# A change to a kernel

A Trainium2 kernel in raw Bass. Each change is traced through the code before it is run; then its result is given, and at the end why.

## The inputs

From the reference program:

~~~python
kernel_name = 'mk_decoder_preln_d2_seqx_r8_d6f03a'
~~~

The reference program's inputs, by name, type and shape:

~~~text
x: float32 [32, 56, 128]
ctx_1024: float32 [32, 1500, 128]
L0_attn_Wq: float32 [128, 128]
L0_attn_Wk: float32 [128, 128]
L0_attn_Wv: float32 [128, 128]
L0_attn_rel_table: float32 [255, 16]
L0_attn_gamma: float32 [128]
L0_attn_beta: float32 [128]
L0_xattn_Wq: float32 [128, 1024]
L0_xattn_bq: float32 [1024]
L0_xattn_Wk: float32 [128, 1024]
L0_xattn_bk: float32 [1024]
L0_xattn_Wv: float32 [128, 1024]
L0_xattn_bv: float32 [1024]
L0_xattn_Wo: float32 [1024, 128]
L0_xattn_bo: float32 [128]
L0_ffn_Wg: float32 [128, 8]
L0_ffn_W1: float32 [8, 128, 512]
L0_ffn_b1: float32 [8, 512]
L0_ffn_W2: float32 [8, 512, 128]
L0_ffn_b2: float32 [8, 128]
L1_attn_k1: float32 [16, 128]
L1_attn_k2: float32 [16, 128]
L1_attn_k3: float32 [16, 128]
L1_attn_a1: float32 [16, 64, 1]
L1_attn_a2: float32 [16, 64, 1]
L1_attn_b1: float32 [16, 64, 1]
L1_attn_b2: float32 [16, 64, 1]
L1_attn_c: float32 [16, 64, 1]
L1_attn_value_weight: float32 [16, 128, 64]
L1_attn_output_weight: float32 [16, 128, 64]
L1_xattn_Wq: float32 [128, 128]
L1_xattn_Wk: float32 [128, 128]
L1_xattn_Wv: float32 [128, 128]
L1_xattn_Wo: float32 [128, 128]
L1_ffn_shared_gate: float32 [256, 128]
L1_ffn_shared_up: float32 [256, 128]
L1_ffn_shared_down: float32 [128, 256]
L1_ffn_gate_w: float32 [8, 128, 256]
L1_ffn_up_w: float32 [8, 128, 256]
L1_ffn_down_w: float32 [8, 256, 128]
L1_ffn_router_w: float32 [8, 128]
L1_ffn_routing_bias: float32 [8]
~~~

## The kernel

This version passes the check below. Parts that the changes do not touch are left out, as marked.

~~~python
import numpy as np
import concourse.bass as bass
from contextlib import ExitStack
from concourse import mybir
ALU = mybir.AluOpType
ACT = mybir.ActivationFunctionType
F32 = mybir.dt.float32
BF16 = mybir.dt.bfloat16
F16 = mybir.dt.float16
AX = mybir.AxisListType.X
B, S, D, H = 32, 56, 128, 16
NT = 16
TP = NT * 128
# ... lines 14 to 20 left out
    def wait_ge(self, sem, n):
        if self.had.get(id(sem), 0) < n:
            self.had[id(sem)] = n
            self.e.wait_ge(sem, n)
class Signal:
    def __init__(self, sem, base, step):
        self.sem, self.base, self.step = sem, base, step
    def __call__(self, n):
        return self.sem, self.base + self.step * n
class Stage:
    def __init__(self, **parts):
        self.parts = parts
    def run(self, engine, e, w):
        if engine in self.parts:
            self.parts[engine](e, w)
def decoder(nc, a, out):
    with ExitStack() as ctx:
# ... lines 38 to 40 left out
        def signal(name, total, step=1):
            if name not in sems:
                sems[name] = [ctx.enter_context(nc.semaphore(name)), 0]
            s = Signal(sems[name][0], sems[name][1], step)
            sems[name][1] += total * step
            return s
        ps = ctx.enter_context(nc.psum_tensor("ps", [128, 8, 512], F32))
        XR = sb("XR", [128, NT, D])
        ident = sb("ident", [128, 128])
        XT = [sb("XT0", [128, TP]), sb("XT1", [128, TP])]
# ... lines 51 to 57 left out
        def mem(n, dt=F32):
            w = n if dt == F32 else (n + 1) // 2
            place["used"] += w
            assert place["used"] <= ARENA_WORDS, place["used"]
            o = place["used"] - w if place["low"] else ARENA_WORDS - place["used"]
            v = ARENA[:, o:o + w]
            return v if dt == F32 else v.bitcast(dt)
# ... lines 65 to 86 left out
        def ln_turn(e, w, k, t, bk, free):
            n = 16 * k + t
            w.wait_ge(*id_in(1))
            if free[bk]:
                w.wait_ge(*free[bk])
            w.wait_ge(*ln_x(n + 1))
            e.transpose(ps[:, bk, 0:128], xn[:, n % 4, :], ident[:, :]).then_inc(ln_t.sem, 1)
            free[bk] = ln_out(n + 1)
        def ln_copy(e, w, k, t, bk):
            n = 16 * k + t
            w.wait_ge(*ln_t(n + 1))
            e.copy(XT[k % 2][:, 128 * t:128 * t + 128], ps[:, bk, 0:128]).then_inc(ln_out.sem, 1)
        def final_dve(e, w, k, t):
            ln_stats(e, w, k, t)
            if t:
# ... lines 102 to 117 stand in the diff
            w.wait_ge(*xr_zero(1))
            for h in range(2):
                e.dma_start(XR[64 * h:64 * h + S, :, :], xv[h]).then_inc(x_in.sem, 16)
            e.dma_start(ident[:, :], a["c_ident"]).then_inc(id_in.sem, 16)
        def first_pool(e, w):
            e.memset(XR[:, :, :], 0.0).then_inc(xr_zero.sem, 1)
# ... lines 124 to 136 left out
        def l0_attn():
# ... lines 138 to 152 left out
            xT = XT[0]
# ... lines 154 to 175 left out
            def load(e, w):
# ... lines 177 to 187 left out
            def prep_pool(e, w):
                e.memset(bT[0:112, :, :], 0.0).then_inc(bias_zero.sem, 1)
            def pe(e, w):
                def scores(t):
# ... lines 192 to 196 left out
                    for r in range(2):
                        rows = slice(64 * r, 64 * r + 64)
# ... lines 199 to 399 left out
        def l0_xattn():
# ... lines 401 to 438 left out
            def prep_pool(e, w):
                e.memset(one1[0:1, :], 1.0).then_inc(one_set.sem, 1)
                e.memset(E, 0.0).then_inc(pad_zero.sem, 1)
# ... lines 442 to 446 left out
            def pe(e, w):
# ... lines 448 to 471 left out
                def scores(t):
# ... lines 473 to 478 left out
                    for c in range(8):
                        for b in range(2):
                            for r in range(2):
                                rows = slice(64 * r, 64 * r + 64)
# ... lines 483 to 486 left out
                def turn(t):
                    w.wait_ge(*divided(t + 1))
                    for g in range(2):
                        w.wait_ge(*free[T_BANK + g])
                        for k in range(4):
                            m = e.transpose(ps[:, T_BANK + g, 128 * k:128 * k + 128],
                                            E[:, t % 3, 4 * g + k].rearrange("p r k -> p (r k)"), ident[:, :])
                        m.then_inc(turned.sem, 1)
                        free[T_BANK + g] = p_cp(2 * t + g + 1)
# ... lines 496 to 628 left out
            def pool(e, w):
                w.wait_ge(*xb_cp(1))
                for t in range(NT):
                    e.tensor_tensor(XR[:, t, :], XR[:, t, :], xb, ALU.add).then_inc(added.sem, 1)
                for t in range(NT + 1):
                    if t < NT:
# ... lines 635 to 637 left out
                        e.tensor_tensor(Ei, Ei, rc[:, i].rearrange("p c r -> p (c r)").unsqueeze(2).broadcast_to([128, 16, 56]),
                                        ALU.mult).then_inc(divided.sem, 1)
                    if t >= 1:
# ... lines 641 to 809 stand in the diff
            def prep_pool(e, w):
                e.memset(oneb, 1.0).then_inc(ones_set.sem, 1)
            def prep_dve(e, w):
                w.wait_ge(*f0_in(len(loads)))
# ... lines 814 to 864 stand in the diff
                e.tensor_tensor(G, L, b8(t2), ALU.subtract).then_inc(gates.sem, 1)
                w.wait_ge(*gate_exp(1))
                e.tensor_reduce(t2, G, AX, ALU.add).then_inc(gates.sem, 1)
                w.wait_ge(*gates(3))
# ... lines 869 to 880 stand in the diff
                w.wait_ge(*kept(4))
                e.tensor_tensor(K1, K1, K2, ALU.add).then_inc(kept.sem, 1)
                e.tensor_tensor(t8, M1, M2, ALU.add).then_inc(weigh.sem, 1)
                w.wait_ge(*weigh(1))
                e.tensor_tensor(t8, t8, G, ALU.mult).then_inc(weigh.sem, 1)
                w.wait_ge(*weigh(2))
                e.tensor_reduce(t3, t8, AX, ALU.add).then_inc(weigh.sem, 1)
                w.wait_ge(*weigh(3))
                e.tensor_scalar(t3, t3, 1e-9, None, ALU.add).then_inc(weigh.sem, 1)
# ... lines 890 to 915 stand in the diff
            ow = mem(1024).rearrange("p (c n) -> p c n", c=8)
            k3 = mem(48)
            tri = mem(128)
# ... lines 919 to 921 left out
            A_, C_, ar, ai = (spare[:, i] for i in range(4))
# ... lines 923 to 928 left out
            xT = XT[1]
            p = "L1_attn_"
            loads = [(vw, a[p + "value_weight"]), (ow, a[p + "output_weight"]), (k3, a[p + "k123"]),
                     (tri, a["c_tri"]), (nv, a["c_n"])]
            row = lambda n: a[p + n].rearrange("(o n) -> o n", o=1).broadcast_to([128, 1024])
            a1_in, a2_in = signal("a1_in", len(loads), 16), signal("a2_in", 5, 16)
            angle, sine, total = signal("angle", 10), signal("sine", 2), signal("total", 4)
# ... lines 936 to 942 left out
            h16 = lambda v: v.rearrange("p (h k) -> p h k", h=16)
            wide = lambda v: v.unsqueeze(2).broadcast_to([128, 16, 64])
            def load(e, w):
# ... lines 946 to 956 stand in the diff
                if r > 1:
                    return
                if part == 0:
                    w.wait_ge(*a1_in(len(loads)))
                    w.wait_ge(*a2_in(3 + 2 * r))
                    e.scalar_tensor_tensor(ar, A_, nv, ar, ALU.mult, ALU.add).then_inc(angle.sem, 1)
                    w.wait_ge(*angle(5 * r + 1))
                    e.tensor_scalar(ai, ar, 1.0 / TWO_PI, 12582912.0, ALU.mult, ALU.add).then_inc(angle.sem, 1)
# ... lines 965 to 978 left out
            def chore_act(e, w, i):
# ... lines 980 to 984 left out
            def pe(e, w):
# ... lines 986 to 1008 left out
                def turn(t):
                    w.wait_ge(*o_add(t + 1))
                    for hf in range(2):
                        if free[5 + hf]:
                            w.wait_ge(*free[5 + hf])
                        for c in range(4):
                            k = 4 * hf + c
                            m = e.transpose(ps[:, 5 + hf, 128 * c:128 * c + 128], O[:, t % 2, 128 * k:128 * k + 128], ident[:, :])
                        m.then_inc(turned.sem, 1)
                        free[5 + hf] = o_cp(2 * t + hf + 1)
# ... lines 1019 to 1114 left out
            def pool(e, w):
                between = stages[4].parts["between"]
                for t in range(NT + 3):
                    stages[4].parts["early_pool"](e, w, t, ("total",))
                    u = t - 1
                    if 0 <= u < NT:
# ... lines 1121 to 1124 left out
                        e.tensor_tensor(h16(O2), h16(Vs[:, u % 3]), wide(z[:, u % 3, 16:32]), ALU.mult).then_inc(o2_mul.sem, 1)
                        w.wait_ge(*o_mul(u + 1))
                        w.wait_ge(*o2_mul(u + 1))
                        e.tensor_tensor(O[:, u % 2], O[:, u % 2], O2, ALU.add).then_inc(o_add.sem, 1)
# ... lines 1129 to 1131 left out
                        between.append(ln_inv(64 + t - 3 + 1))
                    if t < 4:
                        stages[4].parts["chore_pool"](e, w, t)
# ... lines 1135 to 1141 stand in the diff
            hm = mem(2)
            cos, sin = mem(SK), mem(SK)
            cq, sq = mem(64), mem(64)
# ... lines 1145 to 1168 left out
            Y = mem(128)
            YT = mem(2 * 128).rearrange("p (i n) -> p i n", i=2)
            xT = XT[0]
            p = "L1_xattn_"
            loads = [(wq, a[p + "WqT"]), (wqr, a[p + "WqRT"]), (wk, a[p + "WkT"]), (wv, a[p + "WvT"]), (wo, a[p + "WoT"]),
# ... lines 1174 to 1248 left out
            def order():
# ... lines 1250 to 1334 left out
            def sp_step(e, w, step):
                kind, b = step[:2]
                if kind == "query" and b in (0, 3):
# ... lines 1338 to 1344 left out
                    D = QD[:, :, sl]
# ... lines 1346 to 1353 left out
                elif kind == "stack":
# ... lines 1355 to 1357 left out
                    D = KD[b % 2]
# ... lines 1359 to 1367 left out
            def sp(e, w):
                for r in (48, 112):
                    dst, src = ones(KSb, r)
                    e.dma_start(dst, src).then_inc(c2_in.sem, 16)
                pace = None
                for step in order():
                    if step[0] == "score":
                        pace = scored(2 * (NK * step[1] + step[2]) + 2)
                    elif step[0] in ("write", "stack", "fetch") and pace:
                        w.wait_ge(*pace)
                    sp_step(e, w, step)
# ... lines 1379 to 1566 left out
            def dve(e, w):
                w.wait_ge(*c1_in(len(loads)))
                for step in order():
                    dve_step(e, w, step)
# ... lines 1571 to 1573 left out
            def act_step(e, w, step):
# ... lines 1575 to 1597 left out
                elif kind == "score":
# ... lines 1599 to 1602 left out
                    for h in range(2):
                        w.wait_ge(*scored(2 * n + h + 1))
                        e.activation(Pb[0:KT, n % NP_, 448 * h:448 * h + 448], ps[0:KT, b1[h], 0:448], ACT.Exp,
                                     bias=0.0, scale=1.0).then_inc(exped.sem, 1)
# ... lines 1607 to 1684 left out
            return Stage(load=load, chore_pool=chore_pool, between=between, early_sp=early_sp, early_pe=early_pe, early_dve=early_dve,
                         early_act=early_act, early_pool=early_pool, sp=sp, pe=pe, dve=dve, act=act, pool=pool,
                         end=lambda: [ln_t(96), ln_x(96), ln_out(96), ln_inv(96), joined(NT)])
        def l1_ffn():
            wr, rb = mem(8), mem(8)
            wg = mem(9 * 256).rearrange("p (e f) -> p e f", e=9)
# ... lines 1691 to 1700 stand in the diff
                     (rb, a[p + "routing_bias"].rearrange("(o n) -> o n", o=1).broadcast_to([128, 8])),
                     (wg[:, 0:8], a[p + "gate_w"].rearrange("e d f -> d e f")),
                     (wu[:, 0:8], a[p + "up_w"].rearrange("e d f -> d e f")),
                     (wg[:, 8], a[p + "shared_gateT"]), (wu[:, 8], a[p + "shared_upT"]),
# ... lines 1705 to 1762 stand in the diff
                    for mark in stages[k - 1].parts["end"]():
                        w.wait_ge(*mark)
                if k == 5:
                    s.run("load" if engine == "sp" else "prep_" + engine, e, w)
                elif k + 1 < 5 and engine != "dve":
                    stages[k + 1].run("load" if engine == "sp" else "prep_" + engine, e, w)
                s.run(engine, e, w)
        def on_sync(e):
            w = Waits(e)
            first_sp(e, w)
            stages[0].run("load", e, w)
# ... lines 1774 to 1783 stand in the diff
            program("pe", e, w)
        def on_vector(e):
            w = Waits(e)
# ... lines 1787 to 1833 left out
def kernel(**inputs):
# ... lines 1835 to 1842 left out
    for n in ("Wq", "Wk", "Wv", "rel_table", "gamma", "beta"):
        d["L0_attn_" + n] = g["L0_attn_" + n]
    for n in ("Wq", "Wk", "Wv", "Wo", "bo"):
# ... lines 1846 to 1853 stand in the diff
    d["L1_attn_k123"] = _np.concatenate([g["L1_attn_k1"], g["L1_attn_k2"], g["L1_attn_k3"]], 0).T
    for n in ("a1", "a2", "b1", "b2", "c"):
        d["L1_attn_" + n] = g["L1_attn_" + n].reshape(1024)
    row = _np.arange(128)
    row = 16 * (row % 8) + 8 * (row // 32 % 2) + 4 * (row // 64) + row // 8 % 4
    for n in ("Wv", "Wo"):
        d["L1_xattn_" + n + "T"] = g["L1_xattn_" + n].T
    for n in ("Wq", "Wk"):
        d["L1_xattn_" + n + "T"] = g["L1_xattn_" + n][row].T
# ... lines 1863 to 1879 left out
~~~

## The check

Each version is built for the chip and then run in the instruction-level simulator with its race detector on. The run must end, and the outputs must be finite and agree with the reference within bounds. A version can fail by a data race, a semaphore race, a deadlock, NaN or inf, wrong values, a read of memory that it has not written, or a refusal by the build. The simulator fills memory that was never written with NaN and refuses most reads of bytes that still belong to an earlier tile.

## Change 1, to the kernel above

~~~diff
--- before.py
+++ after.py
@@ -102,16 +102,16 @@
                 ln_scale(e, w, k, t - 1)
             if t == NT - 1:
                 ln_scale(e, w, k, t)
-        def final_pe(e, w, k, t, free):
+        def final_pe(e, w, k, t, free, banks=(7, 7)):
             if t:
-                ln_turn(e, w, k, t - 1, 7, free)
+                ln_turn(e, w, k, t - 1, banks[(t - 1) % 2], free)
             if t == NT - 1:
-                ln_turn(e, w, k, t, 7, free)
-        def final_act(e, w, k, t):
+                ln_turn(e, w, k, t, banks[t % 2], free)
+        def final_act(e, w, k, t, banks=(7, 7)):
             if t:
-                ln_copy(e, w, k, t - 1, 7)
+                ln_copy(e, w, k, t - 1, banks[(t - 1) % 2])
             if t == NT - 1:
-                ln_copy(e, w, k, t, 7)
+                ln_copy(e, w, k, t, banks[t % 2])
         free = [None] * 8
         def first_sp(e, w):
             xv = a["x"].rearrange("(t h) s d -> h s t d", h=2)
@@ -641,169 +641,277 @@
                         ln_power(e, w, 2, t - 1)
             return Stage(load=load, prep_pool=prep_pool, prep_dve=prep_dve, pe=pe, dve=dve, act=act, pool=pool,
                          end=lambda: [ln_t(48), ln_x(48), ln_out(48), ln_inv(48)])
-        def top2(e, w, L, M, t1, t8, L2, rev, best, key):
+        def one_hot(e, w, cur, M, t1, t8, rev, best, c):
             b8 = lambda v: v.unsqueeze(2).broadcast_to([128, NT, 8])
-            r8 = rev.unsqueeze(1).broadcast_to([128, NT, 8])
-            cur, c = L, key
-            for k in range(2):
-                e.tensor_reduce(t1, cur, AX, ALU.max).then_inc(best.sem, 1)
-                w.wait_ge(*best(c + 1))
-                e.tensor_tensor(t8, cur, b8(t1), ALU.is_equal).then_inc(best.sem, 1)
-                w.wait_ge(*best(c + 2))
-                e.tensor_tensor(t8, t8, r8, ALU.mult).then_inc(best.sem, 1)
-                w.wait_ge(*best(c + 3))
-                e.tensor_reduce(t1, t8, AX, ALU.max).then_inc(best.sem, 1)
-                w.wait_ge(*best(c + 4))
-                e.tensor_tensor(M[k], t8, b8(t1), ALU.is_equal).then_inc(best.sem, 1)
-                w.wait_ge(*best(c + 5))
-                c += 5
-                if k == 0:
-                    e.tensor_scalar(t8, M[0], -3e38, None, ALU.mult).then_inc(best.sem, 1)
-                    w.wait_ge(*best(c + 1))
-                    e.tensor_tensor(L2, t8, L, ALU.add).then_inc(best.sem, 1)
-                    w.wait_ge(*best(c + 2))
-                    cur, c = L2, c + 2
+            e.tensor_reduce(t1, cur, AX, ALU.max).then_inc(best.sem, 1)
+            w.wait_ge(*best(c + 1))
+            e.tensor_tensor(t8, cur, b8(t1), ALU.is_equal).then_inc(best.sem, 1)
+            w.wait_ge(*best(c + 2))
+            e.tensor_tensor(t8, t8, rev.unsqueeze(1).broadcast_to([128, NT, 8]), ALU.mult).then_inc(best.sem, 1)
+            w.wait_ge(*best(c + 3))
+            e.tensor_reduce(t1, t8, AX, ALU.max).then_inc(best.sem, 1)
+            w.wait_ge(*best(c + 4))
+            e.tensor_tensor(M, t8, b8(t1), ALU.is_equal).then_inc(best.sem, 1)
+            w.wait_ge(*best(c + 5))
+        def top1(e, w, L, M, t1, t8, L2, rev, best):
+            one_hot(e, w, L, M, t1, t8, rev, best, 0)
+            e.tensor_scalar(t8, M, -3e38, None, ALU.mult).then_inc(best.sem, 1)
+            w.wait_ge(*best(6))
+            e.tensor_tensor(L2, t8, L, ALU.add).then_inc(best.sem, 1)
+            w.wait_ge(*best(7))
         def small8(n):
             return [mem(NT * 8).rearrange("p (t e) -> p t e", t=NT) for _ in range(n)]
-        def experts(xT, ne, nchunk, up, down, hT, W, bias, gate, sg, weighted, chore, hidden_zero):
-            jobs = [(x, n) for n in range(4) for x in range(ne)]
+        WD = nc.dram_tensor("token_weights", [2, 8, TP], F32, kind="Internal").ap()
+        NY = 8
+        def experts(xT, order, nchunk, up, down, bias, gate, W, final, due, mid_pe, mid_dve, chores):
+            ne = len(order)
+            K = 4 * ne
+            lead = ne - 8
             per = nchunk * (2 if gate else 1)
-            up_mm, gated = signal("up_mm", len(jobs) * per), signal("gated", len(jobs) * nchunk)
-            hidden, down_mm = signal("hidden", len(jobs) * nchunk if gate else 0), signal("down_mm", len(jobs))
-            summed = signal("ffn_sum", len(jobs) * 4)
+            hT = mem(2 * nchunk * 448).rearrange("p (i c n) -> p i c n", i=2, c=nchunk)
+            Y = mem(NY * 448).rearrange("p (i n) -> p i n", i=NY)
+            acc = mem(2 * 512).rearrange("p (i n) -> p i n", i=2)
+            wT = mem(128)
+            sg = mem(2 * 448).rearrange("p (i n) -> p i n", i=2) if gate else None
+            WB = mem(8 * 512).rearrange("p (x n) -> p x n", x=8)
+            wd = WD[1 if gate else 0]
+            up_mm, gated = signal("up_mm", K * per), signal("gated", K * nchunk)
+            hidden, down_mm = signal("hidden", K * nchunk if gate else 0), signal("down_mm", K)
+            y_cp, scaled, summed = signal("y_cp", K), signal("scaled", K), signal("ffn_sum", K - 4)
+            acc_zero, acc_turn, acc_add = signal("acc_zero", 1), signal("acc_turn", 16), signal("acc_add", 16)
+            weighed, w_turn, w_cp, wd_out = signal("weighed", 1), signal("w_turn", 1), signal("w_cp", 1), signal("wd_out", 1, 16)
+            wb_in = [signal("wb_in%d" % g, 4, 16) for g in range(4)]
+            real = lambda v: v.rearrange("p (b s) -> p b s", b=8)[:, :, 0:56]
+            dense = lambda v: v.rearrange("p (b s) -> p b s", b=8)
+            def used(j):
+                n, i = divmod(j, ne)
+                return summed(n * (ne - 1) + i) if i else scaled(j + 1)
+            def turn_weights(e, w):
+                w.wait_ge(*weighed(1))
+                w.wait_ge(*free[6])
+                e.transpose(ps[:, 6, 0:128], W, ident[:, :]).then_inc(w_turn.sem, 1)
+                free[6] = w_cp(1)
+            def copy_weights(e, w):
+                w.wait_ge(*w_turn(1))
+                e.tensor_copy(wT, ps[:, 6, 0:128]).then_inc(w_cp.sem, 1)
+            def sp(e, w):
+                w.wait_ge(*w_cp(1))
+                e.dma_start(wd.rearrange("x (t p) -> (x t) p", t=NT), wT).then_inc(wd_out.sem, 16)
+                w.wait_ge(*wd_out(1))
+                for n in range(4):
+                    for g in range(4):
+                        if n:
+                            w.wait_ge(*scaled((n - 1) * ne + lead + 2 * g + 2))
+                        e.dma_start(WB[:, 2 * g:2 * g + 2, :], wd[2 * g:2 * g + 2, 512 * n:512 * n + 512]
+                                    .unsqueeze(0).broadcast_to([128, 2, 512])).then_inc(wb_in[g].sem, 16)
+                    if n == 1 and final:
+                        stages[3].parts["load_rest"](e, w)
+                    if n and not final:
+                        store(e, w, n - 1)
+                if not final:
+                    store(e, w, 3)
+            def store(e, w, n):
+                ov = out.rearrange("(t h) s d -> h s t d", h=2)
+                w.wait_ge(*acc_add(4 * n + 4))
+                for h in range(2):
+                    e.dma_start(ov[h][:, 4 * n:4 * n + 4, :], XR[64 * h:64 * h + S, 4 * n:4 * n + 4, :]).then_inc(stored.sem, 16)
             def pe(e, w):
-                def second(k):
-                    x, n = jobs[k]
-                    bk = 6 + k % 2
-                    w.wait_ge(*(hidden if gate else gated)(nchunk * (k + 1)))
-                    if free[bk]:
-                        w.wait_ge(*free[bk])
-                    for t in range(4):
-                        for c in range(nchunk):
-                            m = e.matmul(ps[:, bk, 128 * t:128 * t + 128], hT[:, k % 2, c, 128 * t:128 * t + 128], down(x, c),
-                                         start=(c == 0), stop=(c == nchunk - 1))
-                    m.then_inc(down_mm.sem, 1)
-                    free[bk] = summed(4 * k + 4)
-                    if chore and x == ne - 1:
-                        for t in range(4):
-                            final_pe(e, w, 3, 4 * n + t, free)
+                def turn(n):
+                    w.wait_ge(*free[6])
+                    w.wait_ge(*summed((n + 1) * (ne - 1)))
+                    for i in range(4):
+                        e.transpose(ps[:, 6, 128 * i:128 * i + 128], acc[:, n % 2, 128 * i:128 * i + 128], ident[:, :]) \
+                            .then_inc(acc_turn.sem, 1)
+                    free[6] = acc_add(4 * n + 4)
                 nb = 0
-                for k in range(len(jobs) + 1):
-                    if k < len(jobs):
-                        x, n = jobs[k]
-                        rhs = xT[:, 512 * n:512 * n + 512].rearrange("p (b s) -> p b s", b=8)[:, :, 0:56]
+                for k in range(K + 1):
+                    if k < K:
+                        n, i = divmod(k, ne)
+                        x = order[i]
+                        rhs = real(xT[:, 512 * n:512 * n + 512])
                         for c in range(nchunk):
                             for wt in ([gate, up] if gate else [up]):
-                                bk = nb % 6
+                                bk = nb % 4
                                 nb += 1
                                 if free[bk]:
                                     w.wait_ge(*free[bk])
                                 e.matmul(ps[:, bk, 0:448], wt(x, c), rhs, start=True, stop=True).then_inc(up_mm.sem, 1)
                                 free[bk] = (hidden if gate and wt is up else gated)(nchunk * k + c + 1)
+                    mid_pe(e, w, k)
                     if k >= 1:
-                        second(k - 1)
+                        j = k - 1
+                        n, i = divmod(j, ne)
+                        x = order[i]
+                        bk = 4 + j % 2
+                        w.wait_ge(*(hidden if gate else gated)(nchunk * (j + 1)))
+                        if free[bk]:
+                            w.wait_ge(*free[bk])
+                        for c in range(nchunk):
+                            m = e.matmul(ps[:, bk, 0:448], down(x, c), hT[:, j % 2, c, :], start=(c == 0), stop=(c == nchunk - 1))
+                        m.then_inc(down_mm.sem, 1)
+                        free[bk] = y_cp(j + 1)
+                        if n and i == 2:
+                            turn(n - 1)
+                        if n and final and i in (5, 6):
+                            for t in range(2):
+                                final_pe(e, w, 3, 4 * (n - 1) + 2 * (i - 5) + t, free, (7, 7))
+                turn(3)
+                if final:
+                    for t in range(4):
+                        final_pe(e, w, 3, 12 + t, free, (0, 1))
             def act(e, w):
-                w.wait_ge(*hidden_zero(1))
                 nb = 0
-                for k in range(len(jobs)):
-                    x, n = jobs[k]
-                    for c in range(nchunk):
-                        ov = ps[:, nb % 6, 0:448].rearrange("p (b s) -> p b s", b=8)
+                for k in range(K + 1):
+                    if k < K:
+                        x = order[k % ne]
+                        for c in range(nchunk):
+                            if gate:
+                                if nchunk * k + c >= 2:
+                                    w.wait_ge(*hidden(nchunk * k + c - 1))
+                                w.wait_ge(*up_mm(nb + 1))
+                                e.activation(sg[:, c % 2, :], ps[:, nb % 4, 0:448], ACT.Silu, bias=0.0, scale=1.0) \
+                                    .then_inc(gated.sem, 1)
+                                nb += 2
+                            else:
+                                if k >= 2:
+                                    w.wait_ge(*down_mm(k - 1))
+                                w.wait_ge(*up_mm(nb + 1))
+                                e.activation(hT[:, k % 2, c, :], ps[:, nb % 4, 0:448], ACT.Gelu, bias=bias(x, c), scale=1.0) \
+                                    .then_inc(gated.sem, 1)
+                                nb += 1
+                    if k >= 1:
+                        j = k - 1
+                        n, i = divmod(j, ne)
+                        if j >= NY:
+                            w.wait_ge(*used(j - NY))
+                        w.wait_ge(*down_mm(j + 1))
                         if gate:
-                            g = sg[:, c % 2, :].rearrange("p (b s) -> p b s", b=8)
-                            if nchunk * k + c >= 2:
-                                w.wait_ge(*hidden(nchunk * k + c - 1))
-                            w.wait_ge(*up_mm(nb + 1))
-                            e.activation(g, ov, ACT.Silu, bias=0.0, scale=1.0).then_inc(gated.sem, 1)
-                            nb += 2
+                            e.copy(Y[:, j % NY, :], ps[:, 4 + j % 2, 0:448]).then_inc(y_cp.sem, 1)
                         else:
-                            hv = hT[:, k % 2, c, :].rearrange("p (b s) -> p b s", b=8)[:, :, 0:56]
-                            if k >= 2:
-                                w.wait_ge(*down_mm(k - 1))
-                            w.wait_ge(*up_mm(nb + 1))
-                            e.activation(hv, ov, ACT.Gelu, bias=bias(x, c), scale=1.0).then_inc(gated.sem, 1)
-                            nb += 1
-                    if chore and k >= 1 and jobs[k - 1][0] == ne - 1:
-                        for t in range(4):
-                            final_act(e, w, 3, 4 * jobs[k - 1][1] + t)
-                    if k >= 2 and chore:
-                        chore("act", e, w, k - 2)
-                if chore:
+                            e.activation(Y[:, j % NY, :], ps[:, 4 + j % 2, 0:448], ACT.Identity, bias=bias(order[i], None),
+                                         scale=1.0).then_inc(y_cp.sem, 1)
+                        if n and final and i in (5, 6):
+                            for t in range(2):
+                                final_act(e, w, 3, 4 * (n - 1) + 2 * (i - 5) + t, (7, 7))
+                    if k in chores["act"]:
+                        stages[3].parts["chore_act"](e, w, chores["act"][k])
+                if final:
                     for t in range(4):
-                        final_act(e, w, 3, 12 + t)
+                        final_act(e, w, 3, 12 + t, (0, 1))
             def dve(e, w):
-                for k in range(len(jobs) + 1):
-                    if k < len(jobs) and gate:
+                def weigh(j):
+                    n, i = divmod(j, ne)
+                    x = order[i]
+                    y = dense(Y[:, j % NY, :])
+                    o = y if i else real(acc[:, n % 2, :])
+                    if i == 0:
+                        w.wait_ge(*acc_zero(1))
+                        if n >= 2:
+                            w.wait_ge(*acc_turn(4 * (n - 1)))
+                    w.wait_ge(*y_cp(j + 1))
+                    if x < 8:
+                        w.wait_ge(*wb_in[x // 2](n + 1))
+                        e.tensor_tensor(o, y, real(WB[:, x, :]), ALU.mult).then_inc(scaled.sem, 1)
+                    else:
+                        e.tensor_copy(o, y).then_inc(scaled.sem, 1)
+                def add(j):
+                    n, i = divmod(j, ne)
+                    if i:
+                        o = real(acc[:, n % 2, :])
+                        w.wait_ge(*scaled(j + 1))
+                        if i > 1:
+                            w.wait_ge(*summed(n * (ne - 1) + i - 1))
+                        e.tensor_tensor(o, o, dense(Y[:, j % NY, :]), ALU.add).then_inc(summed.sem, 1)
+                    if n and i == 2:
+                        rows(n - 1)
+                def rows(n):
+                    for t in range(4 * n, 4 * n + 4):
+                        w.wait_ge(*acc_turn(t + 1))
+                        e.tensor_tensor(XR[:, t, :], ps[:, 6, 128 * (t % 4):128 * (t % 4) + 128], XR[:, t, :], ALU.add) \
+                            .then_inc(acc_add.sem, 1)
+                        if final:
+                            w.wait_ge(*acc_add(t + 1))
+                            final_dve(e, w, 3, t)
+                done = 0
+                for k in range(K + 1):
+                    if k < K and gate:
                         if k >= 2:
                             w.wait_ge(*down_mm(k - 1))
-                        w.wait_ge(*hidden_zero(1))
                         for c in range(nchunk):
                             i = nchunk * k + c
-                            hv = hT[:, k % 2, c, :].rearrange("p (b s) -> p b s", b=8)[:, :, 0:56]
-                            o2 = ps[:, (2 * i + 1) % 6, 0:448].rearrange("p (b s) -> p b s", b=8)
-                            g = sg[:, c % 2, :].rearrange("p (b s) -> p b s", b=8)
                             w.wait_ge(*gated(i + 1))
                             w.wait_ge(*up_mm(2 * i + 2))
-                            e.tensor_tensor(hv, o2, g, ALU.mult).then_inc(hidden.sem, 1)
-                    if k == 0:
-                        continue
-                    x, n = jobs[k - 1]
-                    bk = 6 + (k - 1) % 2
-                    w.wait_ge(*down_mm(k))
-                    for t in range(4):
-                        tile = 4 * n + t
-                        o = ps[:, bk, 128 * t:128 * t + 128]
-                        if x > 0:
-                            w.wait_ge(*summed(4 * (k - 2) + t + 1))
-                        if weighted(x):
-                            e.scalar_tensor_tensor(XR[:, tile, :], o, W[:, tile, x:x + 1], XR[:, tile, :],
-                                                   ALU.mult, ALU.add).then_inc(summed.sem, 1)
-                        else:
-                            e.tensor_tensor(XR[:, tile, :], o, XR[:, tile, :], ALU.add).then_inc(summed.sem, 1)
-                    if chore and x == ne - 1:
-                        for t in range(4):
-                            w.wait_ge(*summed(4 * (k - 1) + t + 1))
-                            final_dve(e, w, 3, 4 * n + t)
-                    if k >= 2 and chore:
-                        chore("dve", e, w, k - 2)
+                            e.tensor_tensor(hT[:, k % 2, c, :], ps[:, (2 * i + 1) % 4, 0:448], sg[:, c % 2, :], ALU.mult) \
+                                .then_inc(hidden.sem, 1)
+                    mid_dve(e, w, k)
+                    while done < min(due(k), K):
+                        weigh(done)
+                        if done:
+                            add(done - 1)
+                        done += 1
+                    if k in chores["dve"]:
+                        stages[3].parts["chore_dve"](e, w, chores["dve"][k])
+                add(K - 1)
+                rows(3)
             def pool(e, w):
-                if chore:
+                e.memset(acc, 0.0).then_inc(acc_zero.sem, 1)
+                if final:
                     for t in range(NT):
                         ln_power(e, w, 3, t)
-            return pe, dve, act, pool, [summed(4 * len(jobs)), down_mm(len(jobs)), gated(len(jobs) * nchunk)]
+            return pe, dve, act, pool, sp, turn_weights, copy_weights, weighed, [acc_add(16), scaled(K), y_cp(K)]
         def l0_ffn():
             wg = mem(8)
             w1 = mem(8 * 512).rearrange("p (e f) -> p e f", e=8)
             w2 = mem(8 * 512).rearrange("p (e c n) -> p e c n", e=8, c=4)
             b1 = mem(32).rearrange("p (e c) -> p e c", e=8)
-            b2 = mem(128)
+            b2 = mem(8)
             rev = mem(8)
             val = mem(1)
             tri = mem(128)
             trib, oneb = mem(128, BF16), mem(128, BF16)
             Mb = [mem(128, BF16).rearrange("p (t e) -> p t e", t=NT) for _ in range(2)]
-            L, G, L2, t8, M1, M2, K1, K2, W = small8(9)
+            L, G, L2, t8, M1, M2, K1, K2 = small8(8)
+            W = mem(128)
             t1, t2, t3 = mem(NT), mem(NT), mem(NT)
-            wT = mem(TP)
-            hT = mem(2 * 4 * 512).rearrange("p (i c n) -> p i c n", i=2, c=4)
             xT = XT[0]
             p = "L0_ffn_"
             loads = [(wg, a[p + "Wg"]), (w1, a[p + "W1"].rearrange("e d f -> d e f")),
                      (w2, a[p + "W2"].rearrange("e (c f) d -> f e c d", c=4)),
-                     (b1, a[p + "b1"].rearrange("e f c -> f e c")), (b2[0:8, :], a[p + "b2"]),
+                     (b1, a[p + "b1"].rearrange("e f c -> f e c")), (b2, a[p + "b2"]),
                      (rev, a["c_rev"]), (val, a["c_valid"]), (tri, a["c_tristrict"])]
             f0_in = signal("f0_in", len(loads), 16)
             ones_set, tri_cast = signal("ones_set", 1), signal("tri_cast", 1)
-            hidden_zero = signal("hidden_zero", 1)
             routed, logits = signal("routed", 1), signal("logits", 1)
             gates, gate_exp, best, picked = signal("gates", 5), signal("gate_exp", 1), signal("best", 12), signal("picked", 2)
             counted, kept = signal("counted", 2), signal("kept", 5)
-            weigh, weighed = signal("weigh", 6), signal("weighed", 1)
-            w_turn, w_cp, b2_mm, b2_add = (signal(n, 4) for n in ("w_turn", "w_cp", "b2_mm", "b2_add"))
-            x_pe, x_dve, x_act, x_pool, _ = experts(
-                xT, 8, 4, lambda x, c: w1[:, x, 128 * c:128 * c + 128], lambda x, c: w2[:, x, c, :], hT, W,
-                lambda x, c: b1[:, x, c:c + 1], None, None, lambda x: True,
-                lambda engine, e, w, i: stages[3].parts["chore_" + engine](e, w, i), hidden_zero)
+            weigh = signal("weigh", 6)
+            def count(e, w):
+                w.wait_ge(*ones_set(1))
+                w.wait_ge(*tri_cast(1))
+                w.wait_ge(*picked(2))
+                for k in range(2):
+                    bk = 6 + k
+                    cnt = ps[:, bk, 0:128].rearrange("p (t e) -> p t e", t=NT)
+                    w.wait_ge(*free[bk])
+                    e.matmul(cnt, trib, Mb[k], start=True, stop=False, skip_group_check=True)
+                    for t in range(NT - 1):
+                        m = e.matmul(cnt[:, t + 1:NT, :], oneb, Mb[k][:, t:t + 1, :].broadcast_to([128, NT - 1 - t, 8]),
+                                     start=False, stop=(k == 0 and t == NT - 2), skip_group_check=True)
+                    if k == 1:
+                        for t in range(NT):
+                            m = e.matmul(cnt, oneb, Mb[0][:, t:t + 1, :].broadcast_to([128, NT, 8]), start=False,
+                                         stop=(t == NT - 1), skip_group_check=True)
+                    m.then_inc(counted.sem, 1)
+                    free[bk] = kept((1, 3)[k])
+            def mid_pe(e, w, k):
+                if k == 1:
+                    count(e, w)
+                if k == 2:
+                    turn_weights(e, w)
+            x_pe, x_dve, x_act, x_pool, x_sp, turn_weights, copy_weights, weighed, _ = experts(
+                xT, range(8), 4, lambda x, c: w1[:, x, 128 * c:128 * c + 128], lambda x, c: w2[:, x, c, :],
+                lambda x, c: b2[:, x:x + 1] if c is None else b1[:, x, c:c + 1], None, W, True, lambda k: k, mid_pe,
+                lambda e, w, k: None, {"dve": {8: 0, 10: 1, 12: 2, 18: 3, 20: 4, 22: 5}, "act": {11: 1, 21: 4}})
             def load(e, w):
                 for dst, src in loads:
                     e.dma_start(dst, src).then_inc(f0_in.sem, 16)
@@ -814,51 +922,17 @@
                 e.tensor_copy(trib, tri).then_inc(tri_cast.sem, 1)
             def pe(e, w):
                 w.wait_ge(*f0_in(len(loads)))
-                w.wait_ge(*free[0])
+                w.wait_ge(*free[6])
                 for t in range(NT):
                     w.wait_ge(*ln_out(32 + t + 1))
-                    m = e.matmul(ps[:, 0, 8 * t:8 * t + 8], xT[:, 128 * t:128 * t + 128], wg, start=True, stop=True)
+                    m = e.matmul(ps[:, 6, 8 * t:8 * t + 8], xT[:, 128 * t:128 * t + 128], wg, start=True, stop=True)
                 m.then_inc(routed.sem, 1)
-                free[0] = logits(1)
-                w.wait_ge(*ones_set(1))
-                w.wait_ge(*tri_cast(1))
-                w.wait_ge(*picked(2))
-                for k in range(2):
-                    cnt = ps[:, 1 + k, 0:128].rearrange("p (t e) -> p t e", t=NT)
-                    if free[1 + k]:
-                        w.wait_ge(*free[1 + k])
-                    e.matmul(cnt, trib, Mb[k], start=True, stop=False, skip_group_check=True)
-                    for t in range(NT - 1):
-                        m = e.matmul(cnt[:, t + 1:NT, :], oneb, Mb[k][:, t:t + 1, :].broadcast_to([128, NT - 1 - t, 8]),
-                                     start=False, stop=(k == 0 and t == NT - 2), skip_group_check=True)
-                    if k == 1:
-                        for t in range(NT):
-                            m = e.matmul(cnt, oneb, Mb[0][:, t:t + 1, :].broadcast_to([128, NT, 8]), start=False,
-                                         stop=(t == NT - 1), skip_group_check=True)
-                    m.then_inc(counted.sem, 1)
-                    free[1 + k] = kept((1, 3)[k])
-                w.wait_ge(*weighed(1))
-                for n in range(4):
-                    bk = 3 + n % 2
-                    w.wait_ge(*free[bk])
-                    for i in range(4):
-                        m = e.transpose(ps[0:8, bk, 128 * i:128 * i + 128], W[:, 4 * n + i, :], ident[:, :])
-                    m.then_inc(w_turn.sem, 1)
-                    free[bk] = w_cp(n + 1)
-                    bk = 5 + n % 2
-                    w.wait_ge(*w_cp(n + 1))
-                    w.wait_ge(*free[bk])
-                    for i in range(4):
-                        t = 4 * n + i
-                        m = e.matmul(ps[:, bk, 128 * i:128 * i + 128], wT[0:8, 128 * t:128 * t + 128], b2[0:8, :],
-                                     start=True, stop=True)
-                    m.then_inc(b2_mm.sem, 1)
-                    free[bk] = b2_add(n + 1)
+                free[6] = logits(1)
                 x_pe(e, w)
             def dve(e, w):
                 b8 = lambda v: v.unsqueeze(2).broadcast_to([128, NT, 8])
                 w.wait_ge(*routed(1))
-                e.tensor_copy(L, ps[:, 0, 0:128].rearrange("p (t e) -> p t e", t=NT)).then_inc(logits.sem, 1)
+                e.tensor_copy(L, ps[:, 6, 0:128].rearrange("p (t e) -> p t e", t=NT)).then_inc(logits.sem, 1)
                 w.wait_ge(*logits(1))
                 e.tensor_reduce(t2, L, AX, ALU.max).then_inc(gates.sem, 1)
                 w.wait_ge(*gates(1))
@@ -869,12 +943,13 @@
                 e.reciprocal(t2, t2).then_inc(gates.sem, 1)
                 w.wait_ge(*gates(4))
                 e.tensor_tensor(G, G, b8(t2), ALU.mult).then_inc(gates.sem, 1)
-                top2(e, w, L, (M1, M2), t1, t8, L2, rev, best, 0)
+                top1(e, w, L, M1, t1, t8, L2, rev, best)
+                one_hot(e, w, L2, M2, t1, t8, rev, best, 7)
                 for k in range(2):
                     e.tensor_scalar(Mb[k], (M1, M2)[k], val, None, ALU.mult).then_inc(picked.sem, 1)
                 for k in range(2):
                     w.wait_ge(*counted(k + 1))
-                    e.tensor_scalar((K1, K2)[k], ps[:, 1 + k, 0:128].rearrange("p (t e) -> p t e", t=NT), 895.5, None,
+                    e.tensor_scalar((K1, K2)[k], ps[:, 6 + k, 0:128].rearrange("p (t e) -> p t e", t=NT), 895.5, None,
                                     ALU.is_lt).then_inc(kept.sem, 1)
                     w.wait_ge(*kept(2 * k + 1))
                     e.tensor_tensor((K1, K2)[k], (K1, K2)[k], (M1, M2)[k], ALU.mult).then_inc(kept.sem, 1)
@@ -890,26 +965,18 @@
                 w.wait_ge(*weigh(4))
                 e.reciprocal(t3, t3).then_inc(weigh.sem, 1)
                 w.wait_ge(*weigh(5))
-                e.tensor_tensor(W, G, b8(t3), ALU.mult).then_inc(weigh.sem, 1)
+                e.tensor_tensor(G, G, b8(t3), ALU.mult).then_inc(weigh.sem, 1)
                 w.wait_ge(*weigh(6))
-                e.tensor_tensor(W, W, K1, ALU.mult).then_inc(weighed.sem, 1)
-                for n in range(4):
-                    w.wait_ge(*b2_mm(n + 1))
-                    e.tensor_tensor(XR[:, 4 * n:4 * n + 4, :], ps[:, 5 + n % 2, :].rearrange("p (t n) -> p t n", t=4),
-                                    XR[:, 4 * n:4 * n + 4, :], ALU.add).then_inc(b2_add.sem, 1)
-                w.wait_ge(*b2_add(4))
+                e.tensor_tensor(W.rearrange("p (e t) -> p t e", e=8), G, K1, ALU.mult).then_inc(weighed.sem, 1)
+                copy_weights(e, w)
                 x_dve(e, w)
             def act(e, w):
                 w.wait_ge(*gates(2))
                 e.activation(G, G, ACT.Exp, bias=0.0, scale=1.0).then_inc(gate_exp.sem, 1)
-                for n in range(4):
-                    w.wait_ge(*w_turn(n + 1))
-                    e.copy(wT[0:8, 512 * n:512 * n + 512], ps[0:8, 3 + n % 2, :]).then_inc(w_cp.sem, 1)
                 x_act(e, w)
             def pool(e, w):
-                e.memset(hT, 0.0).then_inc(hidden_zero.sem, 1)
                 x_pool(e, w)
-            return Stage(load=load, prep_pool=prep_pool, prep_dve=prep_dve, pe=pe, dve=dve, act=act, pool=pool,
+            return Stage(load=load, prep_pool=prep_pool, prep_dve=prep_dve, pe=pe, dve=dve, act=act, pool=pool, sp=x_sp,
                          end=lambda: [ln_t(64), ln_x(64), ln_out(64), ln_inv(64)])
         def l1_attn():
             vw = mem(1024)
@@ -946,11 +1013,12 @@
                 for dst, src in loads:
                     e.dma_start(dst, src).then_inc(a1_in.sem, 16)
                 e.dma_start(C_, row("c")).then_inc(a2_in.sem, 16)
-                for r, (an, bn) in enumerate((("a1", "b1"), ("a2", "b2"))):
-                    if r:
-                        w.wait_ge(*total(2))
-                    e.dma_start(A_, row(an)).then_inc(a2_in.sem, 16)
-                    e.dma_start(ar, row(bn)).then_inc(a2_in.sem, 16)
+                e.dma_start(A_, row("a1")).then_inc(a2_in.sem, 16)
+                e.dma_start(ar, row("b1")).then_inc(a2_in.sem, 16)
+            def load_rest(e, w):
+                w.wait_ge(*total(2))
+                e.dma_start(A_, row("a2")).then_inc(a2_in.sem, 16)
+                e.dma_start(ar, row("b2")).then_inc(a2_in.sem, 16)
             def chore_dve(e, w, i):
                 r, part = divmod(i, 3)
                 Pk = (P1, P2)[r] if r < 2 else None
@@ -1135,7 +1203,7 @@
                     stages[4].parts["early_pool"](e, w, t, ("sine", "low"))
             def sp(e, w):
                 stages[4].parts["early_sp"](e, w)
-            return Stage(load=load, chore_dve=chore_dve, chore_act=chore_act, sp=sp, pe=pe, dve=dve, act=act, pool=pool,
+            return Stage(load=load, load_rest=load_rest, chore_dve=chore_dve, chore_act=chore_act, sp=sp, pe=pe, dve=dve, act=act, pool=pool,
                          end=lambda: [ln_t(80), ln_x(80), ln_out(80), ln_inv(80)])
         def l1_xattn():
             wq, wqr, wk, wv, wo = (mem(128) for _ in range(5))
@@ -1691,10 +1759,9 @@
             wu = mem(9 * 256).rearrange("p (e f) -> p e f", e=9)
             wd = mem(9 * 256).rearrange("p (e c n) -> p e c n", e=9, c=2)
             rev = mem(8)
-            L, L2, t8, M1, M2, W = small8(6)
+            L, L2, t8, M1, M2 = small8(5)
+            W = mem(128)
             t1 = mem(NT)
-            sg = mem(2 * 448).rearrange("p (i n) -> p i n", i=2)
-            hT = mem(2 * 2 * 512).rearrange("p (i c n) -> p i c n", i=2, c=2)
             xT = XT[1]
             p = "L1_ffn_"
             loads = [(wr, a[p + "router_wT"]),
@@ -1705,58 +1772,66 @@
                      (wd[:, 0:8], a[p + "down_w"].rearrange("e (c f) d -> f e c d", c=2)),
                      (wd[:, 8], a[p + "shared_downT"].rearrange("(c f) d -> f c d", c=2)),
                      (rev, a["c_rev"])]
-            f1_in, hidden_zero = signal("f1_in", len(loads), 16), signal("hidden_zero", 1)
+            f1_in = signal("f1_in", len(loads), 16)
             routed, logits, logit_exp = signal("routed", 1), signal("logits", 3), signal("logit_exp", 1)
-            best, weigh, weighed = signal("best", 12), signal("weigh", 4), signal("weighed", 1)
-            x_pe, x_dve, x_act, _, x_end = experts(
-                xT, 9, 2, lambda x, c: wu[:, x, 128 * c:128 * c + 128], lambda x, c: wd[:, x, c, :], hT, W,
-                None, lambda x, c: wg[:, x, 128 * c:128 * c + 128], sg, lambda x: x < 8, None, hidden_zero)
+            best, weigh = signal("best", 12), signal("weigh", 4)
+            def mid_pe(e, w, k):
+                if k == 3:
+                    turn_weights(e, w)
+            def mid_dve(e, w, k):
+                if k == 0:
+                    one_hot(e, w, L2, M2, t1, t8, rev, best, 7)
+                if k == 1:
+                    e.tensor_tensor(t8, M1, M2, ALU.add).then_inc(weigh.sem, 1)
+                    w.wait_ge(*weigh(1))
+                    e.tensor_tensor(L, L, t8, ALU.mult).then_inc(weigh.sem, 1)
+                    w.wait_ge(*weigh(2))
+                    e.tensor_reduce(t1, L, AX, ALU.add).then_inc(weigh.sem, 1)
+                    w.wait_ge(*weigh(3))
+                    e.reciprocal(t1, t1).then_inc(weigh.sem, 1)
+                    w.wait_ge(*weigh(4))
+                    e.tensor_tensor(W.rearrange("p (e t) -> p t e", e=8), L, t1.unsqueeze(2).broadcast_to([128, NT, 8]),
+                                    ALU.mult).then_inc(weighed.sem, 1)
+                if k == 3:
+                    copy_weights(e, w)
+            x_pe, x_dve, x_act, x_pool, x_sp, turn_weights, copy_weights, weighed, x_end = experts(
+                xT, (8, 0, 1, 2, 3, 4, 5, 6, 7), 2, lambda x, c: wu[:, x, 128 * c:128 * c + 128], lambda x, c: wd[:, x, c, :],
+                None, lambda x, c: wg[:, x, 128 * c:128 * c + 128], W, False, lambda k: 0 if k < 6 else min(k, 2 * k - 10),
+                mid_pe, mid_dve, {"dve": (), "act": ()})
             def load(e, w):
                 for dst, src in loads:
                     e.dma_start(dst, src).then_inc(f1_in.sem, 16)
             def pe(e, w):
                 w.wait_ge(*f1_in(len(loads)))
-                w.wait_ge(*free[0])
+                w.wait_ge(*free[6])
                 for t in range(NT):
                     w.wait_ge(*ln_out(80 + t + 1))
-                    m = e.matmul(ps[:, 0, 8 * t:8 * t + 8], xT[:, 128 * t:128 * t + 128], wr, start=True, stop=True)
+                    m = e.matmul(ps[:, 6, 8 * t:8 * t + 8], xT[:, 128 * t:128 * t + 128], wr, start=True, stop=True)
                 m.then_inc(routed.sem, 1)
-                free[0] = logits(1)
+                free[6] = logits(1)
                 x_pe(e, w)
             def dve(e, w):
                 w.wait_ge(*f1_in(len(loads)))
                 w.wait_ge(*routed(1))
-                e.tensor_tensor(L, ps[:, 0, 0:128].rearrange("p (t e) -> p t e", t=NT),
+                e.tensor_tensor(L, ps[:, 6, 0:128].rearrange("p (t e) -> p t e", t=NT),
                                 rb.unsqueeze(1).broadcast_to([128, NT, 8]), ALU.add).then_inc(logits.sem, 1)
                 w.wait_ge(*logit_exp(1))
                 e.tensor_scalar(L, L, 1.0, None, ALU.add).then_inc(logits.sem, 1)
                 w.wait_ge(*logits(2))
                 e.reciprocal(L, L).then_inc(logits.sem, 1)
                 w.wait_ge(*logits(3))
-                top2(e, w, L, (M1, M2), t1, t8, L2, rev, best, 0)
-                e.tensor_tensor(t8, M1, M2, ALU.add).then_inc(weigh.sem, 1)
-                w.wait_ge(*weigh(1))
-                e.tensor_tensor(W, L, t8, ALU.mult).then_inc(weigh.sem, 1)
-                w.wait_ge(*weigh(2))
-                e.tensor_reduce(t1, W, AX, ALU.add).then_inc(weigh.sem, 1)
-                w.wait_ge(*weigh(3))
-                e.reciprocal(t1, t1).then_inc(weigh.sem, 1)
-                w.wait_ge(*weigh(4))
-                e.tensor_tensor(W, W, t1.unsqueeze(2).broadcast_to([128, NT, 8]), ALU.mult).then_inc(weighed.sem, 1)
-                w.wait_ge(*weighed(1))
+                top1(e, w, L, M1, t1, t8, L2, rev, best)
                 x_dve(e, w)
             def act(e, w):
                 w.wait_ge(*logits(1))
                 e.activation(L, L, ACT.Exp, bias=0.0, scale=-1.0).then_inc(logit_exp.sem, 1)
                 x_act(e, w)
-            def prep_pool(e, w):
-                e.memset(hT, 0.0).then_inc(hidden_zero.sem, 1)
-            return Stage(load=load, prep_pool=prep_pool, pe=pe, dve=dve, act=act, end=lambda: x_end)
+            return Stage(load=load, pe=pe, dve=dve, act=act, pool=x_pool, sp=x_sp, end=lambda: x_end)
+        stored = signal("stored", 8, 16)
         stages = []
         for k, f in enumerate((l0_attn, l0_xattn, l0_ffn, l1_attn, l1_xattn, l1_ffn)):
             place.update(used=0, low=k % 2 == 0)
             stages.append(f())
-        stored = signal("stored", 2, 16)
         def program(engine, e, w):
             for k, s in enumerate(stages):
                 if k:
@@ -1774,10 +1849,7 @@
             program("sp", e, w)
             for mark in stages[5].parts["end"]():
                 w.wait_ge(*mark)
-            ov = out.rearrange("(t h) s d -> h s t d", h=2)
-            for h in range(2):
-                e.dma_start(ov[h], XR[64 * h:64 * h + S, :, :]).then_inc(stored.sem, 16)
-            w.wait_ge(*stored(2))
+            w.wait_ge(*stored(8))
         def on_tensor(e):
             w = Waits(e)
             first_pe(e, w)
@@ -1846,8 +1918,9 @@
         d["L0_xattn_" + n] = g["L0_xattn_" + n]
     for n in ("bq", "bk", "bv"):
         d["L0_xattn_" + n] = g["L0_xattn_" + n].reshape(8, 128).T
-    for n in ("Wg", "W1", "W2", "b2"):
+    for n in ("Wg", "W1", "W2"):
         d["L0_ffn_" + n] = g["L0_ffn_" + n]
+    d["L0_ffn_b2"] = g["L0_ffn_b2"].T
     d["L0_ffn_b1"] = g["L0_ffn_b1"].reshape(8, 4, 128).transpose(0, 2, 1)
     d["L1_attn_value_weight"] = g["L1_attn_value_weight"].transpose(1, 0, 2).reshape(128, 1024)
     d["L1_attn_output_weight"] = g["L1_attn_output_weight"].transpose(0, 2, 1).reshape(8, 128, 128).transpose(1, 0, 2)
~~~

### Trace

**Step 1. Hunks in order.**
- `final_pe`/`final_act` gain `banks`, default (7, 7), touching PSUM bank 7, or 0 and 1.
- `top2` becomes `one_hot` and `top1`, on semaphore `best`.
- `experts` is rewritten. Up matmuls use banks 0-3, down matmuls 4-5, and accumulator and weight transposes bank 6. New buffers are `Y`, `acc`, `WB` and DRAM `token_weights`; `wT` moves in from `l0_ffn`. New semaphores are `y_cp`, `scaled`, `acc_*`, `w_*`, `wd_out`, `wb_in0..3`.
- `l0_ffn`: `b2` becomes [128, 8], `W` is laid out expert-major, the counts move to banks 6 and 7, and the hT memset goes.
- `l1_attn`: the second half of the load moves to `load_rest`.
- `l1_ffn`: expert order is 8,0..7, with `mid_pe`/`mid_dve`; the router uses bank 6.
- `stored` goes from 2 to 8, and the stores move into `experts.sp`. The host transposes `b2`.

**Step 2. LN banks.** Do PE and ACT agree on the last tiles? `final_pe(12..15, banks=(0,1))` turns tile 11 in bank 1, 12 in 0, 13 in 1, 14 in 0, 15 in 1. `final_act` computes the same `banks[(t-1)%2]`. Tiles 0-10 use bank 7 on both sides. At n=1, i=5, only tile 0 is turned. At i=6, tiles 1 and 2 are turned, and the wait for `ln_out` of tile 0 is met by ACT at k=14. They agree.

**Step 3. `best` counts.** `top1` increments 5+1+1=7, and the second `one_hot` starts at c=7 and ends at 12. The signal total is 12, which matches.

**Step 4. Weight path.** `W.rearrange("p (e t) -> p t e")` receives [p,t,e]. The transpose gives rows (e t) and columns p. The DMA writes `wd.rearrange("x (t p) -> (x t) p")`, so wd[x,128t+p] holds token p of tile t. SP waits `w_cp(1)` before the write and `wd_out(1)` before the reads, as the Trainium skill's DMA page requires for dependent DMAs. WB refill in L0: n=1, g=0 waits `scaled(2)`, after experts 0 and 1 were used. In L1, lead=1: `scaled(3)` covers positions 0..2, which are experts 8, 0 and 1. Both are right.

**Step 5. Down matmul.** `down(x,c)` is [128 f,128 d] as stationary and hT is [128 f,448] moving, so the output is [d,448], under one bank. Bias `b2[:, x:x+1]` is one value per d, and the host gives b2 transposed. Gelu bias is unchanged. The load is ordered before ACT through PE's `f0_in` wait and `up_mm`. Values agree: w*(h·W2+b2).

**Step 6. Y ring.** ACT j=8 waits `used(0)`=scaled(1), and j=9 waits `used(1)`=summed(1). DVE in L0 issues add(1) at k=3. In L1, due is 0 below k=6, then 2, 4, 6, 8, 10, then k. scaled(1) comes at k=6, before ACT needs it at k=9. add(1) comes at k=7, before ACT's k=10. No cycle.

**Step 7. Accumulator.** The first use waits `acc_zero(1)`, and padding columns stay zero. For n=2, weigh(2·ne) waits `acc_turn(4)`, so block 0 has been transposed. `add` for i=1 waits scaled(j+1), which also covers the first write; i>1 waits the preceding summed. Totals are K-4 = 4(ne-1). No hole here.

**Step 8. Deadlock around turn.** L0, n=1: PE at k=11 (j=10) waits summed(7). add(7) follows weigh(8) on DVE at k=9, whose `wb_in0` refill waits only scaled(2). DVE reaches rows(0) at k=12, after PE's turn. Final turn(3) waits summed(28), which `add(K-1)` supplies before rows(3). L1's middle trip, n=2, has j=20, k=21, and summed(16) arrives at DVE k=19. `copy_weights` at L1 k=3 waits PE's turn at k=3, which needs weighed from DVE k=1. All progress.

**Step 9. Chores and loads.** Chore 0 at k=8 waits a2_in(3), and the plain load issues exactly three. `load_rest` waits total(2) and adds two more. Chore 3 at k=18 waits a2_in(5). SP blocks on total(2) before n=2's weights, needed only at weigh(16), k=17. The lines incrementing `total` and those in `chore_act` are left out; by position chore 2 falls at k=12, which fits.

**Step 10. Bank 6, the drain.** PE writes
`e.transpose(ps[:, 6, 128 * i:128 * i + 128], ...).then_inc(acc_turn.sem, 1)` for i=0..3, one increment per transpose. DVE does
`w.wait_ge(*acc_turn(t + 1))`, then `tensor_tensor(XR[:, t, :], ps[:, 6, 128 * (t % 4):...], ...)`.
For n=0: the transpose of i=0 completes and acc_turn=1. DVE's t=0 read of columns 0-127 is released. PE meanwhile writes columns 128-255, 256-383 and 384-511 of the same bank on all 128 partitions. Is there an order between DVE's t=0 read and PE's i=1 write? DVE waited for 1, not 2. PE waited for `free[6]` and summed before the loop only, and nothing inside it. `free[6] = acc_add(4 * n + 4)` guards only the next turn. So no order exists.

**Step 11. Does disjointness save it?** The Trainium skill's PSUM page says a TensorE write and a VectorE read on one bank and quadrant collide even at different columns, and that guarding must be by bank. The columns differ, but bank and all four quadrants are equal. Every printed multi-transpose group in the earlier text increments only after its last one (`m.then_inc(turned.sem, 1)`); this one does not. The pair repeats for n=0..3 in both layers.

**Step 12. Other bank uses.** Router logits in bank 6 signal after the last matmul. Counts in 6 and 7 signal once per bank. Banks 4 and 5 signal after the last chunk. Banks 0-3 hold one matmul each. All are clean.

**Step 13. Output and space.** store(n) waits acc_add(4n+4), eight DMAs add up to stored(8), and the last is waited. L0 ffn grows by about 24 KiB per partition. The arena size and the other stages' totals are left out, so no sum is formed.

**Step 14. Forecast.** Values, counts and progress hold as printed. The one fault found is the unordered pair in bank 6: PE transposes i+1..3 against DVE's read of tile i, first at L0 block 0. It should be reported as a PSUM bank conflict. The remaining doubt is whether the detector orders PSUM by bank or by bytes.

Verdict before the run: it fails with a data race (chance of passing: 32 in 100).

### Result

The version failed with a data race.

~~~text
PsumBankConflict: PSUM bank conflict (core 0): DVE READ(ps) and the earlier PE WRITE(ps) both use PSUM bank 6, partitions 0-31, and nothing orders them: the earlier instruction is PE instruction #2549 and engine DVE is only synchronized with PE instructions through #2546.
Prior Instruction I-4217 :  PE Matmult out=[dt.float32@ps_set+3456:[[4096, 128], [1, 128]]] in=[dt.float32@ident_set:[[128, 128], [1, 128]], dt.float32@ARENA_set+17897:[[44900, 128], [1, 128]]] start_tensor_calc=True stop_tensor_calc=True is_transpose=True tile_size=(128, 128) tile_position=(0, 0)  update:S[acc_turn]++1
Current Instruction I-16025 : DVE TensorTensor wait:S[acc_turn]>=13 out=[dt.float32@XR_set+1536:[[2048, 128], [1, 128]]] in=[dt.float32@ps_set+3072:[[4096, 128], [1, 128]], dt.float32@XR_set+1536:[[2048, 128], [1, 128]]] op=AluOpType.add  update:S[acc_add]++1
~~~

## Trying a fix

Step 10 found this unordered bank-6 pair. The message shows block 3: DVE's `acc_turn>=13` releases tile 12 after PE #2546, while #2549, at `ps_set+3456`, writes the fourth slice. Earlier blocks, contrary to step 10, are ordered by `weigh`'s `y_cp` wait. `rows` must await all four transposes.

~~~diff
--- before.py
+++ after.py
@@ -827,5 +827,5 @@
                 def rows(n):
                     for t in range(4 * n, 4 * n + 4):
-                        w.wait_ge(*acc_turn(t + 1))
+                        w.wait_ge(*acc_turn(4 * n + 4))
                         e.tensor_tensor(XR[:, t, :], ps[:, 6, 128 * (t % 4):128 * (t % 4) + 128], XR[:, t, :], ALU.add) \
                             .then_inc(acc_add.sem, 1)
~~~

With `acc_turn(4 * n + 4)`, DVE first reads bank 6 after the block's last transpose, in both layers; the next turn already waits for `acc_add(4 * n + 4)`. Increments and totals stay the same, no space is added, and the four transposes wait for nothing between them, so no cycle arises. The remaining risk is a fault the stop hid: the left-out middle stages or the second `experts` call with its stores. Chance of passing: 83 in 100.

The patched version passed the check.

The run confirms that waiting for `acc_turn(4 * n + 4)` removes the reported pair and that nothing behind it fails the check; the patched version was not run on a chip. The patch is a cure. In block 3 it gives up adding one tile while later ones are transposed; blocks 0 to 2 had no such overlap. The shared line mends both layers, and the printed code shows no other place to mend.

## Why change 1 failed

The deciding rule is by bank and quadrant, not address; it comes from the message and the Trainium skill's PSUM page, which measured disjoint columns too and reports mostly wrong reads. A chip is exposed whenever the accesses overlap in time (not run).

Before the change, `m.then_inc(down_mm.sem, 1)` followed the bank's last matmul, and DVE's `down_mm(k)` wait came before any read.

The trace in hindsight. Steps 10 and 11 decided it: per-transpose increments, and conflict by bank.

Step 10 is false where it takes n=0 and says "So no order exists". In the first layer `weigh(11)` runs before `rows(0)` and waits `y_cp(12)`; ACT gives that after `down_mm(12)`, which PE issues after `turn(0)`. Step 11, "The pair repeats for n=0..3 in both layers", is false: the same chain covers n=0, 1 and 2, leaving only n=3, where `turn(3)` and `rows(3)` stand after the loops. The second layer's n=3 has the same shape, though the failing run stopped before it. Step 14, "first at L0 block 0", should be block 3.

Its doubt, bank or bytes, is settled: the checker goes by bank. Step 9 on `total` and `chore_act` rested on left-out lines. Step 1 lists all of `w_*` as new semaphores, but `w_turn` and `w_cp` were already signals of `l0_ffn`.

To carry over. When a group of TensorE writes to one bank and quadrant of PSUM signals one by one, check that another engine's access there is ordered against every write of the group, here by a wait for its last one. Trace each loop trip and the drain separately, since waits on later PE work can order every block but the last.
